# A change to a kernel

A Trainium2 kernel in Tile for eight cores. Each change is traced through the code before it is run; then its result is given, and at the end why.

## The inputs

From the reference program:

~~~python
kernel_name = 'mk_sandwich_d1_jaxref_r8_0aab4e'
~~~

The reference program's inputs, by name, type and shape, before any split over the cores:

~~~text
L0_attn_input_states: bfloat16 [4, 512, 512]
L0_attn_in_proj_w: bfloat16 [18560, 512]
L0_attn_conv_w: bfloat16 [10240, 1, 4]
L0_attn_conv_b: bfloat16 [10240]
L0_attn_dt_bias: bfloat16 [128]
L0_attn_A_log: bfloat16 [128]
L0_attn_D: bfloat16 [128]
L0_attn_norm_w: bfloat16 [8192]
L0_attn_out_w: bfloat16 [512, 8192]
L0_ffn_gate_w: bfloat16 [8, 512]
L0_ffn_base_w: bfloat16 [512, 512]
L0_ffn_base_b: bfloat16 [512]
L0_ffn_lora_A: bfloat16 [8, 16, 512]
L0_ffn_lora_B: bfloat16 [8, 512, 16]
~~~

## The kernel

This version passes the check below.

~~~python
import itertools
import math
import concourse.bass as bass
from concourse import mybir
from concourse.kernels.custom_comms import mesh
F = mybir.dt.float32
B = mybir.dt.bfloat16
ACT = mybir.ActivationFunctionType
OP = mybir.AluOpType
AX = mybir.AxisListType
PSUM = bass.MemoryType.PSUM
DRAM = bass.MemoryType.DRAM
GROUPS = [list(range(8))]
ALL = ("core_a", "core_b", "hbm")
EPS = 1e-5
LOG_FLOOR = 2.0 ** -63
STEP_FLOOR = -104.0
SIG_SHIFT = 29.0 * math.log(2.0)
SIG_SCALE = 2.0 ** 29
def input_shard_spec():
    return {
        "L0_attn_dt_bias": (ALL,),
        "L0_attn_A_log": (ALL,),
        "L0_attn_D": (ALL,),
        "L0_attn_norm_w": (ALL,),
        "L0_attn_out_w": (None, ALL),
    }
def kernel(tc, ins, outs):
    nc = tc.nc
    V, S, PE, PL, SY = nc.vector, nc.scalar, nc.tensor, nc.gpsimd, nc.sync
    x_in = ins["L0_attn_input_states"][:, :, :]
    w_in = ins["L0_attn_in_proj_w"][:, :]
    cw_in = ins["L0_attn_conv_w"][:, :, :].rearrange("c o k -> c (o k)")
    cb_in = ins["L0_attn_conv_b"]
    ow_in = ins["L0_attn_out_w"][:, :]
    out = outs[0]
    from contextlib import ExitStack
    ctx = ExitStack()
    with ctx:
        ctx.enter_context(tc.manual_schedule())
        cst = ctx.enter_context(tc.tile_pool(name="cst", bufs=1))
        wk = ctx.enter_context(tc.tile_pool(name="wk", bufs=2))
        sm = ctx.enter_context(tc.tile_pool(name="sm", bufs=2))
        pq = ctx.enter_context(tc.tile_pool(name="pq", bufs=2, space=PSUM))
        pj = ctx.enter_context(tc.tile_pool(name="pj", bufs=4, space=PSUM))
        drp = ctx.enter_context(tc.tile_pool(name="drp", bufs=1, space=DRAM))
        pid = nc.sync.partition_id()
        def mm(o, l, r, start, stop):
            PE.matmul(o, lhsT=l, rhs=r, start=start, stop=stop)
        def psb(shape):
            return pj.tile(shape, B, tag="pj", name="pjb")
        def psf(shape):
            return pj.tile(shape, F, tag="pj", name="pjf")
        def psb(shape, name="pjb"):
            return pj.tile(shape, B, tag="pj", name=name)
        def psf(shape, name="pjf"):
            return pj.tile(shape, F, tag="pj", name=name)
        def psd(name="dbl"):
            return pq.tile([128, 2, 512], F, tag="dbl", name=name)
        def staging(shape, name):
            return wk.tile(shape, B, tag="E", name=name, bufs=6)
        def small(shape, name):
            return wk.tile(shape, B, tag="wx", name=name, bufs=5)
        xo = small([128, 2, 512], "xo")
        for a in range(2):
            SY.dma_start(out=xo[:, a, :], in_=x_in[2 * a:2 * a + 2, bass.ds(pid * 64, 64), :])
        dtw = small([32, 512], "dtw")
        V.memset(dtw[:], 0.0)
        SY.dma_start(out=dtw[0:16, :], in_=w_in[bass.ds(18432 + pid * 16, 16), :])
        def load4(row0):
            t = staging([128, 4, 512], "w4")
            SY.dma_start(out=t[:], in_=w_in[bass.ds(row0, 512), :].rearrange("(a p) d -> p a d", p=128))
            return t
        w4 = [load4(8192 + pid * 1024)]
        wbc = small([128, 2, 512], "wbc")
        SY.dma_start(out=wbc[:, 0, :], in_=w_in[bass.ds(16384 + pid * 128, 128), :])
        SY.dma_start(out=wbc[:, 1, :], in_=w_in[bass.ds(17408 + pid * 128, 128), :])
        cwn = cst.tile([128, 8, 4], B, name="cwn")
        cwbc = cst.tile([128, 2, 4], B, name="cwbc")
        cbx = cst.tile([128, 10], B, name="cbx")
        hp16 = cst.tile([16, 2], B, name="hp16")
        with nc.allow_non_contiguous_dma(reason="per-channel parameters"):
            SY.dma_start(out=hp16[:, 0:1], in_=ins["L0_attn_dt_bias"][:].rearrange("(p o) -> p o", o=1))
            SY.dma_start(out=hp16[:, 1:2], in_=ins["L0_attn_A_log"][:].rearrange("(p o) -> p o", o=1))
            SY.dma_start(out=cwn[:], in_=cw_in[bass.ds(pid * 1024, 1024), :].rearrange("(m p) k -> p m k", p=128))
            SY.dma_start(out=cwbc[:, 0, :], in_=cw_in[bass.ds(8192 + pid * 128, 128), :])
            SY.dma_start(out=cwbc[0:96, 1, :], in_=cw_in[bass.ds(9216 + pid * 128 + 32, 96), :])
            SY.dma_start(out=cwbc[96:128, 1, :], in_=cw_in[bass.ds(9216 + pid * 128, 32), :])
            SY.dma_start(out=cbx[:, 0:8], in_=cb_in[bass.ds(pid * 1024, 1024)].rearrange("(m p) -> p m", p=128))
            SY.dma_start(out=cbx[:, 8:9], in_=cb_in[bass.ds(8192 + pid * 128, 128)].rearrange("(m p) -> p m", p=128))
            SY.dma_start(out=cbx[:, 9:10], in_=cb_in[bass.ds(9216 + pid * 128, 128)].rearrange("(m p) -> p m", p=128))
        ident = cst.tile([128, 128], B, name="ident")
        PL.memset(ident[:], 1.0)
        PL.affine_select(out=ident[:], in_=ident[:], compare_op=OP.is_equal, fill=0.0, base=0, pattern=[[-1, 128]], channel_multiplier=1)
        maskT = cst.tile([128, 128], B, name="maskT")
        PL.memset(maskT[:], SIG_SCALE)
        PL.affine_select(out=maskT[:], in_=maskT[:], compare_op=OP.is_ge, fill=0.0, base=0, pattern=[[1, 128]], channel_multiplier=-1)
        mreset = wk.tile([128, 512], B, name="mreset", tag="si", bufs=4)
        PL.memset(mreset[:], 1.0)
        PL.memset(mreset[:].rearrange("p (c t) -> p c t", c=4)[:, :, 0:1], 0.0)
        sigb = cst.tile([128, 1], F, name="sigb")
        V.memset(sigb[:], -SIG_SHIFT)
        ones_c = cst.tile([128, 1], B, name="ones_c")
        V.memset(ones_c[:], 1.0)
        ones_r = cst.tile([1, 128], B, name="ones_r")
        V.memset(ones_r[:], 1.0)
        xbp = [cst.tile([128, 2, 516], B, name="xbp%d" % q) for q in range(5)]
        for t in xbp:
            V.memset(t[:, :, 0:4], 0.0)
        nhalf = cst.tile([128, 1], F, name="nhalf")
        V.memset(nhalf[:], -0.5)
        def rsqrt(dst, src):
            PL.tensor_tensor(dst, src, nhalf[0:src.shape[0], :], op=OP.pow)
        def ln_stats(src, rows):
            st = sm.tile([128, 6], F, name="lnst")
            V.bn_stats(st[0:rows], src)
            mv = sm.tile([128, 2], F, name="lnmv")
            V.bn_aggr(mv[0:rows], st[0:rows])
            rs = sm.tile([128, 1], F, name="lnrs")
            ve = sm.tile([128, 1], F, name="lnve")
            V.tensor_scalar(ve[0:rows], mv[0:rows, 1:2], EPS, None, op0=OP.add)
            rsqrt(rs[0:rows], ve[0:rows])
            return mv, rs
        id32 = cst.tile([128, 32], B, name="id32")
        with nc.allow_low_precision(reason="sums of zeros and a one"):
            V.tensor_reduce(out=id32[:], in_=ident[:].rearrange("p (g q) -> p q g", g=4), axis=AX.X, op=OP.add)
        ind = cst.tile([128, 4], F, name="ind")
        V.tensor_reduce(out=ind[:], in_=ident[:].rearrange("p (g q) -> p g q", g=4)[:, :, 3:15].rearrange("p g (h s) -> p h g s", s=3), axis=AX.XY, op=OP.add)
        V.tensor_scalar(ind[:], ind[:], -1.0, None, op0=OP.mult)
        rep = cst.tile([16, 4, 32], B, name="rep")
        V.tensor_copy(rep[:], ident[0:16, None, 0:32].to_broadcast([16, 4, 32]))
        SE = cst.tile([128, 4, 512], B, name="SE")
        MEs = [cst.tile([128, 4, 512], B, name="ME%d" % q) for q in range(2)]
        ev0 = cst.tile([128, 8, 4, 64], B, name="ev0")
        ev1 = cst.tile([128, 8, 4, 192], B, name="ev1")
        def evk(b, k, lo=0, hi=8):
            return ev0[:, lo:hi, k, :] if b == 0 else ev1[:, lo:hi, k, (b - 1) * 64:b * 64]
        own0 = small([128, 4, 64], "own0")
        own1 = small([128, 4, 192], "own1")
        tp0 = [psb([128, 4, 128]) for _ in range(2)]
        with tc.collective(replica_groups=GROUPS, shared_outs=[ev0[:], ev1[:]], sems=2) as cc:
            lns = [ln_stats(xo[:, a, :], 128) for a in range(2)]
            for a in range(2):
                mv, rs = lns[a]
                xn = sm.tile([128, 512], B, name="xn")
                V.tensor_scalar(xn[:], xo[:, a, :], mv[:, 0:1], rs[:, 0:1], op0=OP.subtract, op1=OP.mult)
                for k in range(4):
                    PE.transpose(tp0[a][:, k, :], xn[:, k * 128:(k + 1) * 128], ident[:])
                if a == 0:
                    V.tensor_copy(own0[:], tp0[0][:, :, 0:64])
                    cc.remote_dma_broadcast_einops(ev0[:], own0[:], remote_sem=cc.sems[0], repeat="R p k t -> S p R k t")
                    V.tensor_copy(own1[:, :, 0:64], tp0[0][:, :, 64:128])
            V.tensor_copy(own1[:, :, 64:192], tp0[1][:])
            cc.remote_dma_broadcast_einops(ev1[:], own1[:], remote_sem=cc.sems[1], repeat="R p k t -> S p R k t")
            cc.wait_inc(cc.sems[0], 16, acquire=[ev0[:]])
            cc.wait_inc(cc.sems[1], 16, acquire=[ev1[:]])
        PL.memset(SE[:], 1.0)
        for q in range(2):
            PL.tensor_copy(MEs[q][:], ind[:, :, None].to_broadcast([128, 4, 512]))
        WT = cst.tile([128, 4, 2304], B, name="WT")
        dtT = cst.tile([128, 4, 32], B, name="dtT")
        tpd = psb([128, 4, 32])
        for k in range(4):
            PE.transpose(tpd[:, k, :], dtw[0:32, k * 128:(k + 1) * 128], ident[0:32, 0:32])
        V.tensor_copy(dtT[:], tpd[:])
        php = psf([128, 2])
        mm(php[:], rep[:].rearrange("p b q -> p (b q)"), hp16[:], True, True)
        dtb = cst.tile([128, 1], F, name="dtb")
        V.tensor_copy(dtb[:], php[:, 0:1])
        Aneg = cst.tile([128, 1], F, name="Aneg")
        S.activation(Aneg[:], php[:, 1:2], ACT.Exp)
        V.tensor_scalar(Aneg[:], Aneg[:], -1.0, None, op0=OP.mult)
        def prep_x(wt, g2, a0, both=False):
            tp = psb([128, 2, 4, 128])
            for a in range(2):
                for k in range(4):
                    PE.transpose(tp[:, a, k, :], wt[:, a0 + a, k * 128:(k + 1) * 128], ident[:])
            dst = WT[:, :, g2 * 512:(g2 + 1) * 512].rearrange("p k (j i c) -> p k j i c", j=4, i=4)
            for a in range(2):
                (S.copy if a and both else V.tensor_copy)(dst[:, :, :, a0 + a, :], tp[:, a].rearrange("p k (j c) -> p k j c", j=4))
        def prep_o(wt, m, a0, on_act):
            tp = psb([128, 4, 256])
            for a in range(2):
                for k in range(4):
                    PE.transpose(tp[:, k, a * 128:(a + 1) * 128], wt[:, a0 + a, k * 128:(k + 1) * 128], ident[:])
            (S.copy if on_act else V.tensor_copy)(WT[:, :, m * 128:(m + 2) * 128], tp[:])
        warm = cst.tile([128, 1], F, name="warm")
        S.activation(warm[:], sigb[:], ACT.Softplus)
        tpb = psb([128, 4, 256])
        for a in range(2):
            for k in range(4):
                PE.transpose(tpb[:, k, a * 128:(a + 1) * 128], wbc[:, a, k * 128:(k + 1) * 128], ident[:])
        S.copy(WT[:, :, 1024:1152], tpb[:, :, 0:128])
        V.tensor_copy(WT[:, :, 1152:1248], tpb[:, :, 160:256])
        V.tensor_copy(WT[:, :, 1248:1280], tpb[:, :, 128:160])
        prep_x(w4[0], 0, 0, True)
        prep_x(w4[0], 0, 2, True)
        cb = cst.tile([128, 10], F, name="cb")
        cwx = cst.tile([128, 2, 4, 4], B, name="cwx")
        dgb = cst.tile([128, 8, 32], B, name="dgb")
        dgx = cst.tile([128, 32, 32], B, name="dgx")
        V.tensor_copy(cb[:], cbx[:])
        V.tensor_tensor(dgb[:], id32[:, None, :].to_broadcast([128, 8, 32]),
                        cwbc[:].rearrange("p g k -> p (g k)")[:, :, None].to_broadcast([128, 8, 32]), op=OP.mult)
        for i in range(4):
            for j in range(4):
                V.tensor_copy(cwx[32 * i:32 * i + 32, :, j, :],
                              cwn[32 * j:32 * j + 32].rearrange("p (g i) k -> p g i k", g=2)[:, :, i, :])
        V.tensor_tensor(dgx[:], id32[:, None, :].to_broadcast([128, 32, 32]),
                        cwx[:].rearrange("p g j k -> p (g j k)")[:, :, None].to_broadcast([128, 32, 32]), op=OP.mult)
        def inproj(b, q, role, how):
            if how == "one":
                for a in range(2):
                    inproj1(b, q + a, role, a)
                return
            p = psd("inp")
            for a in range(2):
                for k in range(4):
                    mm(p[:, a, :].rearrange("p (r t) -> p r t", r=8), WT[:, k, (q + a) * 128:(q + a + 1) * 128],
                       evk(b, k), k == 0, k == 3)
            (S.copy if how == "act" else V.tensor_copy)(xbp[role][:, :, 4:516], p[:])
        def inproj1(b, q, role, a, on_act=False):
            p = psf([128, 512], "inp1")
            for k in range(4):
                mm(p[:].rearrange("p (r t) -> p r t", r=8), WT[:, k, q * 128:(q + 1) * 128], evk(b, k), k == 0, k == 3)
            (S.copy if on_act else V.tensor_copy)(xbp[role][:, a, 4:516], p[:])
        inproj(0, 8, 0, "act")
        hold = drp.tile([1, 4], B, name="hold")
        SY.dma_start(out=hold[:], in_=xbp[0][0:1, 0, 4:8])
        w4.append(load4(8192 + pid * 1024 + 512))
        w4.append(load4(pid * 1024))
        w4.append(load4(pid * 1024 + 512))
        dbc = cst.tile([128, 8], B, name="dbc")
        nw = cst.tile([128, 8], B, name="nw")
        with nc.allow_non_contiguous_dma(reason="per-channel parameters"):
            dv = ins["L0_attn_D"][:].rearrange("(m s) -> s m", s=2)
            for sx in range(2):
                SY.dma_start(out=dbc[64 * sx:64 * sx + 64, :], in_=dv[sx:sx + 1, :].to_broadcast([64, 8]))
            SY.dma_start(out=nw[:], in_=ins["L0_attn_norm_w"][:].rearrange("(m p) -> p m", p=128))
        inproj(0, 0, 1, "act")
        pdt = psf([128, 512], "pdt")
        for k in range(4):
            for b in range(4):
                mm(pdt[32 * b:32 * b + 32, :].rearrange("p (r t) -> p r t", r=8), dtT[:, k, :], evk(b, k), k == 0, k == 3)
        zz = wk.tile([128, 2, 512], F, name="zz", tag="E", bufs=6)
        cl = wk.tile([128, 2, 512], F, name="cl", tag="E", bufs=6)
        z, nz, cum, lnd = zz[:, 0, :], zz[:, 1, :], cl[:, 0, :], cl[:, 1, :]
        nz2 = wk.tile([128, 512], F, name="nz2", tag="wx", bufs=5)
        S.activation(nz, pdt[:], ACT.Softplus, bias=dtb[:, 0:1])
        V.tensor_scalar(z, nz, LOG_FLOOR, None, op0=OP.max)
        S.activation(lnd, z, ACT.Ln)
        V.tensor_scalar(nz2[:], nz, Aneg[:, 0:1], STEP_FLOOR, op0=OP.mult, op1=OP.max)
        V.tensor_tensor_scan(cum, mreset[:], nz2[:], 0.0, op0=OP.mult, op1=OP.add)
        P = wk.tile([128, 7, 512], B, name="P", tag="rx", bufs=2)
        dbf = cst.tile([128, 8], F, name="dbf")
        nwf = cst.tile([128, 8], F, name="nwf")
        def split(E_, src, o, tmp):
            E_.tensor_copy(P[:, o, :], src)
            E_.tensor_tensor(tmp, src, P[:, o, :], op=OP.subtract)
            E_.tensor_copy(P[:, o + 1, :], tmp)
            E_.tensor_tensor(P[:, o + 2, :], tmp, P[:, o + 1, :], op=OP.subtract)
        inproj(0, 2, 2, "dve")
        split(PL, cum, 0, nz2[:])
        prep_x(w4[1], 1, 0)
        prep_x(w4[1], 1, 2)
        V.tensor_tensor(z, cum, lnd, op=OP.subtract)
        split(V, z, 3, nz)
        ows = []
        for q in range(2):
            t = staging([128, 2, 1024], "ows")
            SY.dma_start(out=t[:], in_=ow_in[q * 256:(q + 1) * 256, :].rearrange("(a p) d -> p a d", p=128))
            ows.append(t)
        scS = drp.tile([16, 3, 4, 512], B, name="scS")
        scM = drp.tile([16, 4, 4, 512], B, name="scM")
        def scr_store(bs):
            for b in bs:
                SY.dma_start(out=scS[:, :, b, :], in_=P[32 * b:32 * b + 16, 3:6, :])
            for b in bs:
                SY.dma_start(out=scM[:, 0:3, b, :], in_=P[32 * b:32 * b + 16, 0:3, :])
        def load_se(bs):
            for g in range(4):
                SY.dma_start(out=SE[32 * g + 3:32 * g + 15, bs], in_=scS[4 * g:4 * g + 4, :, bs, :].rearrange("h s b t -> (h s) b t"))
        def load_me(b):
            for g in range(4):
                SY.dma_start(out=MEs[b % 2][32 * g:32 * g + 3], in_=scM[4 * g:4 * g + 4, 0:3, b, :].rearrange("h s t -> s h t"))
        def load_ebc(b):
            ebc = wk.tile([128, 8, 384], B, name="ebc", bufs=1)
            sv = scM[:, 3, b, 128:512].rearrange("(m s) t -> s m t", s=2)
            for s in range(2):
                SY.dma_start(out=ebc[64 * s:64 * s + 64], in_=sv[s:s + 1].to_broadcast([64, 8, 384]))
            return ebc
        cu4 = cum.rearrange("p (c t) -> p c t", c=4)
        vv = wk.tile([128, 3, 128], F, name="vv", tag="wx", bufs=5)
        t12 = cst.tile([128, 1], F, name="t12")
        wexp = wk.tile([128, 6, 128], B, name="wexp", tag="wx", bufs=5)
        PAIR = {(0, 1): 0, (1, 2): 1, (2, 3): 2, (0, 2): 3, (1, 3): 4, (0, 3): 5}
        bsh = cst.tile([128, 3], F, name="bsh")
        def logs():
            V.tensor_tensor(vv[:], cu4[:, 0:3, 127:128].to_broadcast([128, 3, 128]), cu4[:, 0:3, :], op=OP.subtract)
            V.tensor_tensor(vv[:], vv[:], lnd.rearrange("p (c t) -> p c t", c=4)[:, 0:3, :], op=OP.add)
            V.tensor_tensor(t12[:], cu4[:, 1, 127:128], cu4[:, 2, 127:128], op=OP.add)
            V.tensor_scalar(bsh[:, 0:1], cu4[:, 1, 127:128], -SIG_SHIFT, None, op0=OP.add)
            V.tensor_scalar(bsh[:, 1:2], cu4[:, 2, 127:128], -SIG_SHIFT, None, op0=OP.add)
            V.tensor_scalar(bsh[:, 2:3], t12[:], -SIG_SHIFT, None, op0=OP.add)
        def decays():
            S.activation(P[:, 6, :], cum, ACT.Sigmoid, bias=sigb[:, 0:1])
            S.activation(wexp[:, 0:3, :], vv[:], ACT.Sigmoid, bias=sigb[:, 0:1])
            S.activation(wexp[:, 3, :], vv[:, 0, :], ACT.Sigmoid, bias=bsh[:, 0:1])
            S.activation(wexp[:, 4, :], vv[:, 1, :], ACT.Sigmoid, bias=bsh[:, 1:2])
            S.activation(wexp[:, 5, :], vv[:, 0, :], ACT.Sigmoid, bias=bsh[:, 2:3])
            for b in range(4):
                SY.dma_start(out=scM[:, 3, b, :], in_=P[32 * b:32 * b + 16, 6, :])
            ebcs[0] = load_ebc(0)
        def decays_T():
            tpw = psb([128, 6, 128])
            for q in range(6):
                PE.transpose(tpw[:, q, :], wexp[:, q, :], ident[:])
            V.tensor_scalar(wT[:], tpw[:], SIG_SCALE, None, op0=OP.mult)
        wT = cst.tile([128, 6, 128], B, name="wT")
        ebcs = {}
        scr_store([0])
        load_se(slice(0, 1))
        load_me(0)
        scr_store([1, 2, 3])
        load_se(slice(1, 4))
        sts = [{} for _ in range(4)]
        def bc_conv(b):
            p = psd("bcc")
            bcT = wk.tile([128, 2, 512], B, name="bcT", bufs=1)
            for k in range(4):
                for i in range(4):
                    for q in range(2):
                        o = 32 * ((i + q) % 4)
                        mm(p[o:o + 32, q, :], dgb[32 * i:32 * i + 32, q * 4 + k, :], xbp[0][32 * i:32 * i + 32, q, k + 1:k + 513], k == 0, k == 3)
            for q in range(2):
                S.activation(bcT[:, q, :], p[:, q, :], ACT.Silu, bias=cb[:, 8 + q:9 + q])
            sts[b]["bcT"] = bcT
        def cbt_unit(b):
            bcT = sts[b]["bcT"]
            cbd = wk.tile([128, 4, 128], B, name="cbd")
            cbo = wk.tile([128, 768], B, name="cbo")
            pd = psf([128, 4, 128], "cbdp")
            for J in range(4):
                mm(pd[:, J, :], bcT[:, 0, J * 128:(J + 1) * 128], bcT[:, 1, J * 128:(J + 1) * 128], J == 0, J == 3)
            V.tensor_tensor(cbd[:], pd[:], maskT[:, None, :].to_broadcast([128, 4, 128]), op=OP.mult)
            po_ = psd("cbop")
            pf = po_[:].rearrange("p a t -> p (a t)")
            mm(pf[:, 0:384], bcT[:, 0, 0:128], bcT[:, 1, 128:512], True, False)
            mm(pf[:, 384:512], bcT[:, 0, 256:384], bcT[:, 1, 384:512], False, True)
            mm(pf[:, 512:768], bcT[:, 0, 128:256], bcT[:, 1, 256:512], True, True)
            S.copy(cbo[:], pf[:, 0:768])
            sts[b]["cbd"], sts[b]["cbo"] = cbd, cbo
        def cbt(b, J, c):
            o = {0: 0, 2: 384, 1: 512}[J] + (c - J - 1) * 128
            return sts[b]["cbo"][:, o:o + 128]
        def E_unit(b, c):
            E = wk.tile([128, 16, 128], B, name="E", tag="E", bufs=6)
            sts[b].setdefault("E", []).append(E)
            qs = [psd("Eps") for _ in range(2)]
            for g in range(4):
                mm(qs[g // 2][:, g % 2, :].rearrange("p (h t) -> p h t", h=4), SE[32 * g:32 * g + 15, b, c * 128:(c + 1) * 128],
                   MEs[b % 2][32 * g:32 * g + 15, :, c * 128:(c + 1) * 128], True, True)
            for hf in range(2):
                S.activation(E[:, hf * 8:hf * 8 + 8].rearrange("p h t -> p (h t)"), qs[hf][:].rearrange("p g t -> p (g t)"), ACT.Sigmoid, bias=sigb[:, 0:1])
        def x_conv(b, g2):
            st = sts[b]
            xT = st["xT", g2] = wk.tile([128, 4, 512], B, name="xT", bufs=2)
            xd = st["xd", g2] = wk.tile([128, 4, 512], B, name="xd", bufs=4)
            qs = [psd("xcv") for _ in range(2)]
            for k in range(4):
                for j in range(4):
                    for i in range(4):
                        mm(qs[i // 2][32 * j:32 * j + 32, i % 2, :], dgx[32 * i:32 * i + 32, (g2 * 4 + j) * 4 + k, :],
                           xbp[1 + 2 * g2 + j // 2][32 * i:32 * i + 32, j % 2, k + 1:k + 513], k == 0, k == 3)
            for i in range(4):
                m = g2 * 4 + i
                S.activation(xT[:, i, :], qs[i // 2][:, i % 2, :], ACT.Silu, bias=cb[:, m:m + 1])
        def xd_unit(b, g2):
            xT, xd = sts[b]["xT", g2], sts[b]["xd", g2]
            for i in range(4):
                m = g2 * 4 + i
                V.tensor_scalar(xd[:, i, :], xT[:, i, :], dbf[:, m:m + 1], None, op0=OP.mult)
        def xt_unit(b, c):
            st = sts[b]
            tp = psb([128, 8, 128], "xtp")
            for m in range(8):
                PE.transpose(tp[:, m, :], st["xT", m // 4][:, m % 4, c * 128:(c + 1) * 128], ident[:])
            xtc = wk.tile([128, 1024], B, name="xt", bufs=6)
            V.tensor_copy(xtc[:], tp[:].rearrange("p m t -> p (m t)"))
            st.setdefault("xt", []).append(xtc)
        def gate(n, hf):
            b, c = divmod(n, 4)
            sg = wk.tile([128, 4, 2, 128], B, name="sg", bufs=3)
            for mp in range(2):
                p = psf([128, 4, 128], "gatep")
                pv = p[:].rearrange("p (m c) t -> p m (c t)", m=2)
                for a in range(2):
                    m = 10 + hf * 4 + mp * 2 + a
                    for k in range(4):
                        mm(pv[:, a, :].rearrange("p (r t) -> p r t", r=4), WT[:, k, m * 128:(m + 1) * 128], evk(b, k, 2 * c, 2 * c + 4),
                           a == 0 and k == 0, a == 1 and k == 3)
                S.activation(sg[:, mp * 2:mp * 2 + 2].rearrange("p m c (s a) -> p (m c) s a", s=8),
                             p[:].rearrange("p m (a s) -> p m s a", s=8), ACT.Silu)
            for q in range(2):
                sts[b]["sg", c + q, hf] = sg[:, :, q, :]
        def wx_unit(n, J):
            b, c = divmod(n, 4)
            if n > 15 or J >= c:
                return
            st = sts[b]
            wx = wk.tile([128, 16, 64], B, name="wx", bufs=5)
            (V if n in (14, 15) and J == c - 1 else PL).tensor_tensor(wx[:], st["xt"][J][:].rearrange("p (h d) -> p h d", h=16),
                             wT[:, PAIR[(J, c)], 32 * b:32 * b + 16, None].to_broadcast([128, 16, 64]), op=OP.mult)
            st.setdefault(("wx", c), {})[J] = wx
        def M_unit(n):
            b, c = divmod(n, 4)
            M = sts[b]["E"][c]
            V.tensor_tensor(M[:], M[:], sts[b]["cbd"][:, c, None, :].to_broadcast([128, 16, 128]), op=OP.mult)
        def inter(n, hf):
            b, c = divmod(n, 4)
            st = sts[b]
            xd = st["xd", hf][:, :, c * 128:(c + 1) * 128]
            if c == 0:
                st["si", c, hf] = xd
                return
            pit = psf([128, 4, 128], "pit")
            for mq in range(4):
                m = hf * 4 + mq
                for J in range(c):
                    mm(pit[:, mq, :], st["wx", c][J][:].rearrange("p h d -> p (h d)")[:, m * 128:(m + 1) * 128], cbt(b, J, c),
                       mq == 0 and J == 0, mq == 3 and J == c - 1)
            si = wk.tile([128, 4, 128], B, name="si", bufs=4)
            V.scalar_tensor_tensor(si[:], pit[:], SIG_SCALE, ebcs[b][:, hf * 4:hf * 4 + 4, c * 128 - 128:c * 128], op0=OP.mult, op1=OP.mult)
            V.tensor_tensor(si[:], si[:], xd, op=OP.add)
            st["si", c, hf] = si[:]
        def y_unit(n, hf):
            b, c = divmod(n, 4)
            st = sts[b]
            M, xt = st["E"][c], st["xt"][c]
            if hf == 0:
                st["gt", c] = wk.tile([128, 8, 128], B, name="gt")
            gt = st["gt", c]
            hs = slice(hf * 4, hf * 4 + 4)
            yp = psf([128, 4, 128], "yp")
            onpe = b == 3
            if onpe:
                mm(yp[:], ident[:], st["si", c, hf], True, False)
            for mq in range(4):
                for s in range(2):
                    h = (hf * 4 + mq) * 2 + s
                    mm(yp[64 * s:64 * s + 64, mq, :], xt[:, h * 64:(h + 1) * 64], M[:, h, :], mq == 0 and not onpe, mq == 3)
            if onpe:
                V.tensor_tensor(gt[:, hs, :].rearrange("p m (s a) -> p m s a", s=8), yp[:].rearrange("p m (a s) -> p m s a", s=8),
                                st["sg", c, hf].rearrange("p m (s a) -> p m s a", s=8), op=OP.mult)
                return
            V.tensor_tensor(gt[:, hs, :].rearrange("p m (s a) -> p m s a", s=8), yp[:].rearrange("p m (a s) -> p m s a", s=8),
                            st["si", c, hf].rearrange("p m (a s) -> p m s a", s=8), op=OP.add)
            V.tensor_tensor(gt[:, hs, :], gt[:, hs, :], st["sg", c, hf], op=OP.mult)
        def sq_unit(n):
            b, c = divmod(n, 4)
            sq = wk.tile([128, 8, 128], B, name="sq", bufs=1)
            S.activation(sq[:], sts[b]["gt", c][:], ACT.Square)
            sts[b]["sq", c] = sq
        def tree_unit(n):
            b, c = divmod(n, 4)
            sq = sts[b]["sq", c]
            for w in (4, 2, 1) if b < 3 else ():
                V.tensor_tensor(sq[:, 0:w, :], sq[:, 0:w, :], sq[:, w:2 * w, :], op=OP.add)
        def pss_unit(n):
            if n < 0:
                return
            b, c = divmod(n, 4)
            pss = psf([128, 1], "pss")
            mr = 1 if b < 3 else 8
            for m in range(mr):
                mm(pss[:], sts[b]["sq", c][:, m, :], ones_c[:], m == 0, m == mr - 1)
            ve = sm.tile([128, 1], F, name="ve")
            V.tensor_scalar(ve[:], pss[:], 1.0 / 1024.0, EPS, op0=OP.mult, op1=OP.add)
            rs = sm.tile([128, 1], F, name="rs")
            rsqrt(rs[:], ve[:])
            sts[b]["rs"] = rs
        def po_unit(n):
            if n < 0:
                return
            b, c = divmod(n, 4)
            po = psf([128, 512], "po")
            for m in range(8):
                mm(po[:], sts[b]["gt", c][:, m, :], owT[:, m, :], m == 0, m == 7)
            sts[b]["po"] = po
        def send_unit(n):
            if n < 0:
                return
            b, c = divmod(n, 4)
            st = sts[b]
            if c == 0:
                st["send"] = wk.tile([128, 4, 512], B, name="send", bufs=1)
            if b == 3:
                S.activation(st["send"][:, c, :], st["po"][:], ACT.Copy, scale=st["rs"][:, 0:1])
            else:
                V.tensor_scalar(st["send"][:, c, :], st["po"][:], st["rs"][:, 0:1], None, op0=OP.mult)
        recv = {}
        def exchange(b):
            lo = 64 * (b % 2)
            if lo == 0:
                recv[b] = wk.tile([128, 8, 512], B, name="recv", tag="rx", bufs=2)
            else:
                recv[b] = recv[b - 1]
            mesh.tile_mesh_alltoall_device(tc, recv[b][lo:lo + 64], sts[b]["send"][:], "R (S a) c o -> S (c a) R o", replica_groups=GROUPS)
        owT = cst.tile([128, 8, 512], B, name="owT")
        def prep_ow(m0):
            tp = psb([128, 2, 512])
            for a in range(2):
                for oq in range(4):
                    PE.transpose(tp[:, a, oq * 128:(oq + 1) * 128], ows[oq // 2][:, oq % 2, (m0 + a) * 128:(m0 + a + 1) * 128], ident[:])
            for a in range(2):
                V.tensor_scalar(owT[:, m0 + a, :], tp[:, a, :], nwf[:, m0 + a:m0 + a + 1], None, op0=OP.mult)
        bwT = cst.tile([128, 4, 512], B, name="bwT")
        glT = cst.tile([128, 4, 136], B, name="glT")
        lbT = cst.tile([128, 512], B, name="lbT")
        bb_r = cst.tile([1, 512], B, name="bb_r")
        def prep_ffn():
            t = staging([128, 4, 512], "bws")
            SY.dma_start(out=t[:], in_=ins["L0_ffn_base_w"][:, :].rearrange("(a p) d -> p a d", p=128))
            t2 = staging([128, 4, 512], "fws")
            SY.dma_start(out=t2[:, 0, :], in_=ins["L0_ffn_lora_A"][:, :, :].rearrange("e r d -> (e r) d"))
            SY.dma_start(out=t2[0:8, 1, :], in_=ins["L0_ffn_gate_w"][:, :])
            with nc.allow_non_contiguous_dma(reason="32-byte runs"):
                for oq in range(4):
                    SY.dma_start(out=t2[:, 2, oq * 128:(oq + 1) * 128].rearrange("p (e r) -> p e r", e=8),
                                 in_=ins["L0_ffn_lora_B"][:, oq * 128:(oq + 1) * 128, :].rearrange("e o r -> o e r"))
            SY.dma_start(out=bb_r[:], in_=ins["L0_ffn_base_b"][:].rearrange("(o n) -> o n", o=1))
            yield
            yield
            for h in range(2):
                tp = psb([128, 4, 256])
                for a in range(2):
                    for k in range(4):
                        PE.transpose(tp[:, k, a * 128:(a + 1) * 128], t[:, 2 * h + a, k * 128:(k + 1) * 128], ident[:])
                V.tensor_copy(bwT[:, :, h * 256:(h + 1) * 256], tp[:])
                yield
            tp = psb([128, 4, 136])
            for k in range(4):
                PE.transpose(tp[:, k, 0:128], t2[:, 0, k * 128:(k + 1) * 128], ident[:])
                PE.transpose(tp[:, k, 128:136], t2[0:8, 1, k * 128:(k + 1) * 128], ident[0:8, 0:8])
            V.tensor_copy(glT[:], tp[:])
            yield
            tp = psb([128, 512])
            for oq in range(4):
                PE.transpose(tp[:, oq * 128:(oq + 1) * 128], t2[:, 2, oq * 128:(oq + 1) * 128], ident[:])
            V.tensor_copy(lbT[:], tp[:])
        def xrows(v, bs):
            return v[bs[0]:bs[-1] + 1].rearrange("b (q r) o -> (b q) r o", r=8)
        xrs = {}
        def load_xr(bs):
            xrs[bs[0]] = wk.tile([64 * len(bs), 512], B, name="xr", tag="xr", bufs=2)
            SY.dma_start(out=xrs[bs[0]][:], in_=xrows(x_in, bs)[:, bass.ds(pid, 1), :].rearrange("q r o -> q (r o)"))
        def stats(src, R):
            st = sm.tile([128, 6], F, name="lnst")
            V.bn_stats(st[0:R], src)
            mv = sm.tile([128, 2], F, name="lnmv")
            V.bn_aggr(mv[0:R], st[0:R])
            ve = sm.tile([128, 1], F, name="lnve")
            V.tensor_scalar(ve[0:R], mv[0:R, 1:2], EPS, None, op0=OP.add)
            rs = sm.tile([128, 1], F, name="lnrs")
            rsqrt(rs[0:R], ve[0:R])
            return mv[0:R, 0:1], rs[0:R, 0:1]
        def ffn(bs):
            last = bs == [2, 3]
            prs = []
            def base():
                prs.append(psf([R, 512]))
                mm(prs[0][:], ones_r[:, 0:R], bb_r[:], True, False)
                for k in range(4):
                    mm(prs[0][:], xnT[:, k, :], bwT[:, k, :], False, False)
            rv = recv[bs[0]]
            R = 64 * len(bs)
            xr = xrs[bs[0]]
            x1 = wk.tile([R, 512], F, name="x1", bufs=1)
            if last:
                pa = psf([R, 512])
                for r in range(8):
                    mm(pa[:], ident[0:R, 0:R], rv[0:R, r, :], r == 0, r == 7)
            else:
                pa = x1
                V.tensor_tensor(rv[:, 0:4, :], rv[:, 0:4, :], rv[:, 4:8, :], op=OP.add)
                yield
                V.tensor_tensor(rv[:, 0:2, :], rv[:, 0:2, :], rv[:, 2:4, :], op=OP.add)
                V.tensor_tensor(x1[:], rv[:, 0, :], rv[:, 1, :], op=OP.add)
            yield
            mu, rs = stats(pa[:], R)
            V.tensor_scalar(x1[:], pa[:], mu, None, op0=OP.subtract)
            V.scalar_tensor_tensor(x1[:], x1[:], rs, xr[:], op0=OP.mult, op1=OP.add)
            yield
            mu, rs = stats(x1[:], R)
            xn = sm.tile([R, 512], B, name="xn")
            V.tensor_scalar(xn[:], x1[:], mu, rs, op0=OP.subtract, op1=OP.mult)
            yield
            tp = psb([128, 4, R])
            for k in range(4):
                PE.transpose(tp[:, k, :], xn[:, k * 128:(k + 1) * 128], ident[0:R, 0:R])
            xnT = wk.tile([128, 4, R], B, name="xnT", bufs=1)
            V.tensor_copy(xnT[:], tp[:])
            yield
            pl = psf([R, 136])
            for k in range(4):
                mm(pl[:], xnT[:, k, :], glT[:, k, :], k == 0, k == 3)
            lg = sm.tile([R, 8], F, name="lg")
            V.tensor_copy(lg[:], pl[:, 128:136])
            low = sm.tile([R, 8, 16], B, name="low")
            V.tensor_copy(low[:], pl[:, 0:128].rearrange("p (e r) -> p e r", e=8))
            mx = sm.tile([R, 8], F, name="mx")
            V.max(out=mx[:], in_=lg[:])
            nh = sm.tile([R, 1], F, name="nh")
            V.tensor_scalar(nh[:], mx[:, 0:1], mx[:, 1:2], -0.5, op0=OP.add, op1=OP.mult)
            th = sm.tile([R, 8], F, name="th")
            S.activation(th[:], lg[:], ACT.Tanh, bias=nh[:, 0:1])
            keep = sm.tile([R, 8], F, name="keep")
            V.tensor_scalar(keep[:], lg[:], mx[:, 1:2], None, op0=OP.is_ge)
            if last:
                base()
            yield
            wf = sm.tile([R, 8], F, name="wf")
            V.scalar_tensor_tensor(wf[:], th[:], 1.0, keep[:], op0=OP.add, op1=OP.mult)
            V.tensor_tensor(low[:], low[:], wf[:, :, None].to_broadcast([R, 8, 16]), op=OP.mult)
            yield
            tl = psb([128, R])
            PE.transpose(tl[:], low[:].rearrange("p e r -> p (e r)"), ident[0:R, 0:R])
            lT = sm.tile([128, R], B, name="lT")
            V.tensor_copy(lT[:], tl[:])
            yield
            if not last:
                base()
            pr = prs[0]
            mm(pr[:], lT[:], lbT[:], False, True)
            yield
            mu, rs = stats(pr[:], R)
            t3 = wk.tile([R, 512], F, name="t3", tag="wx", bufs=5)
            fin = sm.tile([R, 512], B, name="fin", bufs=1)
            V.tensor_scalar(t3[:], pr[:], mu, None, op0=OP.subtract)
            V.scalar_tensor_tensor(fin[:], t3[:], rs, x1[:], op0=OP.mult, op1=OP.add)
            yield
            al = wk.tile([R, 8, 512], B, name="al", tag="rx", bufs=2)
            with tc.collective(replica_groups=GROUPS, shared_outs=[al[:]], sems=2) as cc:
                for q in range(2):
                    rows = slice(64 * q, 64 * q + 64)
                    cc.remote_dma_broadcast_einops(al[rows], fin[rows], remote_sem=cc.sems[q], repeat="R p o -> S p R o")
                for q in range(2):
                    cc.wait_inc(cc.sems[q], 16, acquire=[al[64 * q:64 * q + 64]])
            yield
            for q, b in enumerate(bs):
                SY.dma_start(out=xrows(out, [b]), in_=al[64 * q:64 * q + 64])
        V.tensor_copy(dbf[:], dbc[:])
        V.tensor_copy(nwf[:], nw[:])
        bc_conv(0)
        x_conv(0, 0)
        inproj1(0, 4, 3, 0, True)
        inproj1(0, 5, 3, 1, True)
        prep_o(w4[2], 10, 0, True)
        inproj(0, 6, 4, "one")
        prep_o(w4[2], 12, 2, True)
        xd_unit(0, 0)
        x_conv(0, 1)
        prep_o(w4[3], 14, 0, False)
        prep_o(w4[3], 16, 2, False)
        logs()
        gate(0, 0)
        xd_unit(0, 1)
        gate(0, 1)
        cbt_unit(0)
        xt_unit(0, 0)
        E_unit(0, 0)
        xt_unit(0, 1)
        M_unit(0)
        prep_ow(0)
        inproj1(1, 8, 0, 0)
        E_unit(0, 1)
        M_unit(1)
        decays()
        xt_unit(0, 2)
        xt_unit(0, 3)
        inproj1(1, 9, 0, 1)
        E_unit(0, 2)
        prep_ow(2)
        decays_T()
        wx_unit(1, 0)
        prep_ow(4)
        E_unit(0, 3)
        prep_ow(6)
        load_xr([0, 1])
        load_xr([2, 3])
        inter(0, 0)
        inter(0, 1)
        def G(n, hf):
            if n < 16:
                gate(n, hf)
        def I(n, hf):
            if n < 16:
                inter(n, hf)
        extra = [iter(())]
        def X():
            next(extra[0], None)
        def Mu(n):
            if n < 16:
                M_unit(n)
        def warm_pe(count):
            p = psf([128, 512], "warmp")
            for q in range(count):
                mm(p[:], ident[:], owT[:, q % 8, :], q == 0, q == count - 1)
        f01, f23 = ffn([0, 1]), ffn([2, 3])
        def step01():
            next(f01, None)
        def step23():
            next(f23, None)
        for n in range(16):
            b, c = divmod(n, 4)
            nb = b + 1
            def A(f, *a):
                if nb < 4:
                    f(nb, *a)
            if c == 0 and b < 3:
                load_me(nb)
            if c == 3 and b < 3:
                ebcs[nb] = load_ebc(nb)
            if n == 0:
                extra[0] = prep_ffn()
            if c == 2:
                A(E_unit, 0)
            y_unit(n, 0)
            y_unit(n, 1)
            pss_unit(n - 1)
            sq_unit(n)
            if b == 3:
                if c == 1:
                    G(n + 1, 0)
                if c < 3:
                    I(n + 1, 0)
                    I(n + 1, 1)
            if c == 0 and n > 0:
                A(inproj, 8, 0, "act")
            po_unit(n - 1)
            if c == 3:
                A(x_conv, 1)
            if b < 3 and c < 3:
                I(n + 1, 0)
                I(n + 1, 1)
            if c == 2:
                A(E_unit, 1)
            send_unit(n - 1)
            if c == 0:
                wx_unit(n + 2, 0)
                if b < 3:
                    wx_unit(n + 2, 1)
                if b > 0:
                    exchange(b - 1)
                if b < 3:
                    wx_unit(n + 3, 0)
                X()
                Mu(n + 2)
                A(inproj, 0, 1, "act")
                X()
                A(inproj, 2, 2, "act")
                tree_unit(n)
                X()
                A(bc_conv)
                X()
            elif c == 1:
                if b == 3:
                    wx_unit(n + 2, 0)
                wx_unit(n + 2, 1)
                wx_unit(n + 2, 2)
                A(cbt_unit)
                Mu(n + 2)
                X()
                if b < 3:
                    G(n + 1, 0)
                A(x_conv, 0)
                tree_unit(n)
                X()
                G(n + 1, 1)
                X()
                A(xd_unit, 0)
                X()
                if b == 3:
                    step01()
                    step01()
                    step01()
            elif c == 2:
                X()
                A(inproj1, 4, 3, 0)
                X()
                Mu(n + 2)
                A(inproj1, 5, 3, 1)
                X()
                A(E_unit, 2)
                A(inproj1, 6, 4, 0)
                tree_unit(n)
                X()
                A(inproj1, 7, 4, 1)
                A(E_unit, 3)
                X()
                if b == 3:
                    step01()
            else:
                if n == 15:
                    step01()
                    break
                Mu(n + 2)
                G(n + 1, 0)
                tree_unit(n)
                X()
                A(xd_unit, 1)
                X()
                G(n + 1, 1)
                X()
                A(xt_unit, 0)
                wx_unit(n + 2, 0)
                A(xt_unit, 1)
                X()
                A(xt_unit, 2)
                A(xt_unit, 3)
                if n == 11:
                    wx_unit(14, 1)
                I(n + 1, 0)
                I(n + 1, 1)
                X()
        pss_unit(15)
        po_unit(15)
        send_unit(15)
        exchange(3)
        for _ in extra[0]:
            pass
        for _ in range(5):
            step01()
        warm_pe(6)
        step23()
        step23()
        step23()
        step01()
        step01()
        for _ in f23:
            pass
~~~

## The check

Each version is built for the chip and then run in the instruction-level simulator with its race detector on. The run must end, and the outputs must be finite and agree with the reference within bounds. A version can fail by a data race, a semaphore race, a deadlock, NaN or inf, wrong values, a read of memory that it has not written, or a refusal by the build. The simulator fills memory that was never written with NaN and refuses most reads of bytes that still belong to an earlier tile. Tile gives a tile its slot at its first write; tiles of one tag take their slots in the order in which the code first writes them, while other ready work may be reordered; a deadlock over slots is found when the kernel is built. The race detector takes semaphore waits and drains, with what follows from them, as order. Queue order serves between TensorE's matmuls and transposes, except in the row-tile case below; on another engine it does not order a compute instruction's write after an earlier compute instruction's read, whatever the distance. It also counts as data races, when nothing orders them, two engines on one PSUM bank and 32-partition quadrant, reads included; two matmuls from different row tiles of one tiling mode into one bank and quadrant; and two Pool instructions in which different Q7 cores both read or both write the same 16 partitions, the cores being counted from each operand's start partition. A wait on an engine's compute instruction covers its earlier compute instructions. Most reads of SBUF or PSUM bytes last written under another tensor's name are refused, padding included.

## Change 1, to the kernel above

~~~diff
--- before.py
+++ after.py
@@ -575,7 +575,7 @@
             rv = recv[bs[0]]
             R = 64 * len(bs)
             xr = xrs[bs[0]]
-            x1 = wk.tile([R, 512], F, name="x1", bufs=1)
+            x1 = wk.tile([R, 512], F, name="x1", tag="E", bufs=6)
             if last:
                 pa = psf([R, 512])
                 for r in range(8):
@@ -616,8 +616,7 @@
             S.activation(th[:], lg[:], ACT.Tanh, bias=nh[:, 0:1])
             keep = sm.tile([R, 8], F, name="keep")
             V.tensor_scalar(keep[:], lg[:], mx[:, 1:2], None, op0=OP.is_ge)
-            if last:
-                base()
+            base()
             yield
             wf = sm.tile([R, 8], F, name="wf")
             V.scalar_tensor_tensor(wf[:], th[:], 1.0, keep[:], op0=OP.add, op1=OP.mult)
@@ -628,8 +627,6 @@
             lT = sm.tile([128, R], B, name="lT")
             V.tensor_copy(lT[:], tl[:])
             yield
-            if not last:
-                base()
             pr = prs[0]
             mm(pr[:], lT[:], lbT[:], False, True)
             yield
@@ -783,7 +780,6 @@
                 if b == 3:
                     step01()
                     step01()
-                    step01()
             elif c == 2:
                 X()
                 A(inproj1, 4, 3, 0)
@@ -798,8 +794,6 @@
                 A(inproj1, 7, 4, 1)
                 A(E_unit, 3)
                 X()
-                if b == 3:
-                    step01()
             else:
                 if n == 15:
                     step01()
@@ -825,17 +819,12 @@
                 X()
         pss_unit(15)
         po_unit(15)
+        step01()
         send_unit(15)
         exchange(3)
         for _ in extra[0]:
             pass
-        for _ in range(5):
-            step01()
-        warm_pe(6)
-        step23()
-        step23()
-        step23()
-        step01()
-        step01()
+        for step in (step01, step01, step01, step23, step01, step23, step01, step23, step01, step01, step23, step23, step01):
+            step()
         for _ in f23:
             pass
~~~

### Trace

1. The hunks in order.
 - `x1` leaves its own `bufs=1` tag for tag `E`, `bufs=6`.
 - `base()` is now called in the gate segment for both generators: it allocates a `pj` tile and issues five matmuls.
 - The later `if not last: base()` goes.
 - The third `step01()` at c == 1 of b == 3 goes.
 - The `step01()` at c == 2 goes.
 - A `step01()` is added between `po_unit(15)` and `send_unit(15)`.
 - The tail loses `warm_pe(6)` (one `pj` tile) and gains a tuple mixing `step01` and `step23`.

2. Do the calls still exhaust `f01`? Its segments, split at the yields, are: s1 first `rv` add; s2 two adds, writing `x1`; s3 stats and residual; s4 stats and `xn`; s5 `tp`, `xnT`; s6 `pl`, gate values, `base()`; s7 `wf`, `low`; s8 `tl`, `lT`; s9 the closing matmul into `pr`; s10 stats and `fin`; s11 collective; s12 output DMAs. That is 12 calls. Before: 3 + 1 + 1 + 5 + 2 = 12. Now: 2 at n=13, 1 at n=15, 1 before `send_unit(15)`, and 8 in the tuple, again 12. `f23` has 11 segments; five are taken in the tuple and `for _ in f23` takes the rest. No output is lost.

3. Is data ready where each segment now stands? s1 and s2 at n=13 read `recv[0]`, filled by `exchange(0)` at n=4 and `exchange(1)` at n=8. s3 at n=15 uses `xrs[0]`, loaded before the loop. `f23`'s first segment reads `recv[2]`; `exchange(2)` is at n=12 and `exchange(3)` stands above the tuple. The producers precede the readers in the code, so Tile has a dependency to follow.

4. The tuple makes lifetimes overlap: s7, `f23` 1, s8, `f23` 2, s9, `f23` 3, s10, s11, `f23` 4, `f23` 5, s12. `f23` 2 writes its `x1` before s10 of `f01` reads the older one in `V.scalar_tensor_tensor(fin[:], t3[:], rs, x1[:], ...)`. One buffer would block VectorE in front of its own release; does tag `E` give two? The `E` tiles are the four `w4`, `zz`, `cl`, two `ows`, sixteen `E`, and `bws`, `fws`. The last `E_unit` calls, for block 3, are issued at n=10 (the first two early, then 2 and 3). At n=13 s2 claims a slot after those four; the two slots of the preceding `E` tiles, from block 2, were last read by `y_unit` at n=10 and n=11. So `f01`'s `x1` gets one of these and `f23`'s another, or one freed by `y_unit(12)` or later. The six slots suffice, with no cycle.

5. Does `x1` fit such a slot and get written in full? [128, 512] fp32 is 2048 bytes per partition; an `E` tile of [128, 16, 128] bf16 is 4096, so the slot size does not grow and the old 2 KiB is given back. `zz` already put fp32 in this tag. `V.tensor_tensor(x1[:], rv[:, 0, :], rv[:, 1, :], ...)` writes all of it for `f01`, and `V.tensor_scalar(x1[:], pa[:], mu, ...)` for `f23`, before any read. No stale bytes are read.

6. `xnT` still has `bufs=1`. `f01` writes it in s5. Its readers are the `pl` matmuls and `base()`, both in s6 now; under the former placement `base()` read it in s9. `f23` writes its `xnT` in its fourth segment, after s11 in the code. The slot is free by then through completed PE reads, and the moved `base()` shortens the hold.

7. The `pj` tag has four banks. From the tail: `tp`01, `pl`01, `pr`01, `pa`23, `tl`01, `tp`23, `pl`23, `pr`23, `tl`23. `tl`01 takes the bank of `tp`01, drained by the `xnT` copy of s5. `tp`23 takes that of `pl`01, drained by `lg` and `low` in s6. `pl`23 takes that of `tl`01, whose last read is s8's `lT` copy, already in the code before `f23` 4. `pr`23 takes that of `pa`23, read in `f23` 2. Every reuse waits only on earlier instructions. Before these, `pss` and `po` of n=15 are read in `pss_unit(15)` and `send_unit(15)`, the latter ahead of s5.

8. `pr`01 stays an open accumulation group from s6 to s9 while `pa`23 and `tl`01 are written. Could their start flags clear its bits? In the Trainium skill's PSUM page a `first_mm` clears only the 2 KiB bank that holds its output, over the quadrants written. The intruders sit in other banks: at that moment `pr`01, `pa`23 and `tl`01 are three live tiles of four slots. The final `mm(pr[:], lT[:], lbT[:], False, True)` therefore adds as intended. `base()` sees `R`, `xnT` and `prs` of its own generator, `xnT` bound in the segment before.

9. The `sm` tiles have two buffers. `stats` results are consumed inside the same segment everywhere, so interleaving keeps no `lnmv` or `lnrs` across steps. `send_unit(15)` reads `st["rs"]`, tag `rs`, not `lnrs`, so the inserted s4 does not recycle it. `lg`, `low`, `mx`, `th`, `keep`, `wf`, `lT` have one live tile per generator, two slots. `fin` has one slot, but `f23`'s comes in its ninth segment, after the s11 broadcast of `f01`; that wait points backwards.

10. Is there a loop across cores? PE's `pa`23 waits for `exchange(3)`, and `tl`01 stands behind it, so the `f01` collective needs every core's block 3. Each core's `send_unit(15)` and `exchange(3)` depend on nothing in s5 or later, so all sends can finish. `al`01 then takes the `rx` slot of `recv[0]`, last read in s2; `al`23 takes `recv[2]`'s, last read in `f23` 1. s12's output DMAs come after two more `f23` segments, but `al`01 is not overwritten meanwhile: the other `rx` slot serves `al`23.

11. `warm_pe` produced a tile nobody read; its removal takes no needed wait. `t3` in tag `wx` first appears in s10, after `inter(15)` at n=14 has read the last `wx` tiles.

12. Weighing: the arithmetic is unchanged, and the counts of segments and slots close. The riskiest access is `f23`'s write of `x1` while `f01`'s lives; `tag="E", bufs=6`, with block 2's slots released by `y_unit`, closes it. The forecast is that the version ends cleanly with correct values.

Verdict before the run: it passes the check (chance of passing: 90 in 100).

### Result

The version passed the check.

## Why change 1 passed

A near version deadlocked:

~~~text
concourse.bass_interp.DeadlockException: Deadlock detected!
Tile x1_3425 (needed by I-3447, InstTensorScalarPtr from kernel.py::591) is waiting for a slot of tag 'x1' (without tag= or offset=, a tile's tag is its name) of pool 'wk' (bufs=1); all of that tag's slots are held by x1_3211.
If the tiles on a line above must be live at the same time, raise bufs= for their tag or give some of them another tag.
Core 0, ins I-3448, InstTensorScalarPtr from kernel.py::592 deadlocked waiting for instruction I-3447, InstTensorScalarPtr from kernel.py::591 to complete in instruction I-3448
[cut]
~~~

From that version to this one:

~~~diff
--- before.py
+++ after.py
@@ -576,5 +576,5 @@
             R = 64 * len(bs)
             xr = xrs[bs[0]]
-            x1 = wk.tile([R, 512], F, name="x1", bufs=1)
+            x1 = wk.tile([R, 512], F, name="x1", tag="E", bufs=6)
             if last:
                 pa = psf([R, 512])
~~~

The order in the tail tuple makes the two `x1` tiles live together. The second `step23` call issues `V.tensor_scalar(x1[:], pa[:], mu, None, op0=OP.subtract)` for `f23`. The last read of `f01`'s tile, `V.scalar_tensor_tensor(fin[:], t3[:], rs, x1[:], op0=OP.mult, op1=OP.add)`, comes two `step01` calls later, on the same VectorE.

With `bufs=1` the write waits for a release that stands behind it in VectorE's order. The near version shows this: `x1_3425`, needed by I-3447, waits for the only slot of tag 'x1', held by `x1_3211`. The message names no generator, but by the diff's line numbers line 591 is that subtraction, and it is the first write of an `x1` tile only for `f23`; `x1_3211` is then `f01`'s tile.

The line `tag="E", bufs=6` removes the wait. Block 3's four `E` tiles are claimed at n=10, so the six `E` tiles before `f01`'s are block 2's third and fourth and those four. `y_unit(10)` and `y_unit(11)` have read those, and both stand before n=13. So each of the two `x1` tiles finds a slot already released. Each is 2048 bytes in a slot of 4096. The rule that one tag shares `bufs` slots comes from the message.

In the kernel before the change the first `f23` write followed all but the last two `f01` calls, so `fin` was already computed.

The trace in hindsight. The forecast was right. Step 4 decided it: it named the overlap, the VectorE read that would stand behind the blocked write, and the two free `E` slots. Recounted: 2 + 1 + 1 + 8 = 12 `step01` calls for 12 segments, five `step23` calls of 11 segments with the rest drained, and nine `pj` tiles over four banks, all as stated. The result settles the slot orders of `E`, `pj`, `rx` and `sm` as free of deadlock under the checker, and the open `pr` group of step 8 as right in value there. It settles nothing about the chip. No step rested on lines left out.

To carry over. When two generators that share one-buffer tags are interleaved more tightly, list for each such tag the second generator's first write and the first generator's last read, and check that the read is issued first or that the tag has a further slot already released.
